# A change to a kernel

A Trainium2 kernel in Tile for eight cores. Each change is traced through the code before it is run; then its result is given, and at the end why.

## The inputs

From the reference program:

~~~python
kernel_name = 'mk_macaron_d1_jaxref_r8_2306fb'
~~~

The reference program's inputs, by name, type and shape, before any split over the cores:

~~~text
L0_attn_x: bfloat16 [1, 1024, 256]
L0_attn_w_qkv: bfloat16 [256, 768]
L0_attn_w_g: bfloat16 [256, 256]
L0_attn_w_proj: bfloat16 [256, 256]
L0_attn_gn_weight: bfloat16 [256]
L0_attn_gn_bias: bfloat16 [256]
L0_ffn_gate_w: bfloat16 [256, 768]
L0_ffn_up_w: bfloat16 [256, 768]
L0_ffn_down_w: bfloat16 [768, 256]
L0_ffn_gate_scale: bfloat16 [768]
L0_ffn_up_scale: bfloat16 [768]
L0_ffn_down_scale: bfloat16 [256]
~~~

## The kernel

This version passes the check below.

~~~python
import ml_dtypes
import numpy as np
import concourse.bass as bass
import concourse.tile as tile
from concourse import mybir
from concourse.libnrt import PhysicalAddress, get_dma_mask_from_physical, logical_to_physical_core_id
F32 = mybir.dt.float32
BF16 = mybir.dt.bfloat16
FP16 = mybir.dt.float16
I16 = mybir.dt.int16
ACTF = mybir.ActivationFunctionType
ALU = mybir.AluOpType
AX = mybir.AxisListType
ENG = mybir.EngineType
EPS = 1e-5
GROUPS = [list(range(8))]
SENDERS = [(1, 2), (3, 4, 5), (6, 7)]
def input_shard_spec():
    return {"L0_attn_x": (None, ("core_a", "core_b", "hbm"), None)}
def _core_tables():
    C, H, D, T = 256, 16, 16, 1024
    d = np.arange(C)
    j = d // 2
    dim_scale = (2.0 * j + 0.4 * C) / (1.4 * C)
    inv_freq = 1.0 / 10000.0 ** (2.0 * j / C)
    pos = np.arange(T, dtype=np.float64)[:, None]
    scale = dim_scale[None, :] ** (pos / 512.0)
    ang = inv_freq[None, :] * pos
    gamma = 1.0 - 2.0 ** (-5.0 - (d // D))
    dec = gamma[None, :] ** pos
    sgn = np.where(d % 2 == 0, -1.0, 1.0)[None, :]
    cos, sin = np.cos(ang) * scale, np.sin(ang) * scale * sgn
    qf, kf = dec * D ** -0.5, EPS / dec
    tab = np.concatenate([cos * kf, sin * kf, cos * qf, sin * qf], axis=1)
    earlier = np.zeros((8, 128, 7, 128))
    for r in range(8):
        for c in range(r):
            earlier[r, :, c] = np.eye(128)
    return tab.astype(ml_dtypes.bfloat16), earlier.reshape(8 * 128, 7 * 128).astype(ml_dtypes.bfloat16)
def _consts():
    p = np.arange(128)
    causal = (p[:, None] % 64 <= np.arange(64)[None, :]).astype(np.float64)
    same = (p[:, None] // 16 == p[None, :] // 16).astype(np.float64)
    pair = (p[:, None] // 32 == p[None, :] // 32).astype(np.float64)
    blk32 = ((p[:, None] % 32) // 16 == np.arange(32)[None, :] // 16).astype(np.float64)
    rest = np.concatenate([same, same / 16.0, pair, causal, blk32], axis=1)
    return np.eye(128).astype(ml_dtypes.bfloat16), rest.astype(ml_dtypes.bfloat16)
def kernel(tc, ins, outs):
    nc = tc.nc
    pid = nc.sync.partition_id()
    tab_np, earlier_np = _core_tables()
    id_np, rest_np = _consts()
    dram = dict(
        tab=nc.inline_tensor(tab_np, name="xpos_tab"),
        earlier=nc.inline_tensor(earlier_np, name="earlier_chunks"),
        ident=nc.inline_tensor(id_np, name="ident_mat"),
        rest=nc.inline_tensor(rest_np, name="const_mats"),
    )
    with (
        tc.sbuf_pool(name="sb", bufs=1) as sb,
        tc.psum_pool(name="ps", bufs=7) as ps,
        tc.psum_pool(name="pw", bufs=1) as pw,
        tc.manual_schedule(engines={ENG.PE, ENG.Activation, ENG.DVE, ENG.Pool, ENG.SP}),
    ):
        _body(tc, nc, ins, outs, pid, dram, sb, ps, pw)
def _body(tc, nc, ins, outs, pid, dram, sb, ps, pw):
    V, A, G, P, S = nc.vector, nc.scalar, nc.gpsimd, nc.tensor, nc.sync
    out = outs[0]
    x = ins["L0_attn_x"]
    def bank(shape, dt=F32, name="bank"):
        return ps.tile(shape, dt, tag="b", name=name)
    def t(shape, dt, name):
        return sb.tile(shape, dt, name=name)
    x_sb = t([128, 256], BF16, "x_sb")
    S.dma_start(out=x_sb[:], in_=x[0])
    ident = t([128, 128], BF16, "ident")
    A.dma_start(out=ident[:], in_=dram["ident"][:, :])
    wg_r = t([128, 2, 768], BF16, "wg_r")
    wu_r = t([128, 2, 768], BF16, "wu_r")
    wd_r = t([128, 6, 256], BF16, "wd_r")
    gview = ins["L0_ffn_gate_w"][:, :].rearrange("(k p) i -> p k i", p=128)
    uview = ins["L0_ffn_up_w"][:, :].rearrange("(k p) i -> p k i", p=128)
    dview = ins["L0_ffn_down_w"][:, :].rearrange("(k p) o -> p k o", p=128)
    for h in range(2):
        s = slice(h * 384, (h + 1) * 384)
        S.dma_start(out=wg_r[:, :, s], in_=gview[:, :, s])
        S.dma_start(out=wu_r[:, :, s], in_=uview[:, :, s])
    for h in range(2):
        S.dma_start(out=wd_r[:, 3 * h:3 * h + 3, :], in_=dview[:, 3 * h:3 * h + 3, :])
    gnv = t([6, 128], BF16, "gnv")
    S.dma_start(out=gnv[0:2, :], in_=ins["L0_attn_gn_weight"][:].rearrange("(a b) -> a b", b=128))
    S.dma_start(out=gnv[2:4, :], in_=ins["L0_attn_gn_bias"][:].rearrange("(a b) -> a b", b=128))
    wqkv = t([128, 2, 768], BF16, "wqkv")
    qview = ins["L0_attn_w_qkv"][:, :].rearrange("(k p) i -> p k i", p=128)
    S.dma_start(out=wqkv[:, :, 512:768], in_=qview[:, :, 512:768])
    S.dma_start(out=wqkv[:, :, 0:512], in_=qview[:, :, 0:512])
    wpr = t([128, 2, 256], BF16, "wpr")
    S.dma_start(out=wpr[:], in_=ins["L0_attn_w_proj"][:, :].rearrange("(k p) i -> p k i", p=128))
    tab = t([128, 4, 256], BF16, "tab")
    S.dma_start(out=tab[:], in_=dram["tab"][bass.ds(pid * 128, 128), :].rearrange("p (a c) -> p a c", a=4))
    cst = t([128, 480], BF16, "cst")
    S.dma_start(out=cst[:], in_=dram["rest"][:, :])
    same16, blk16, pair = (cst[:, 128 * i:128 * i + 128] for i in range(3))
    causal, blk32 = cst[:, 384:448], cst[:, 448:480]
    wgt = t([128, 2, 256], BF16, "wgt")
    S.dma_start(out=wgt[:], in_=ins["L0_attn_w_g"][:, :].rearrange("(k p) i -> p k i", p=128))
    gs_b = t([128, 768], BF16, "gs_b")
    S.dma_start(out=gs_b[:], in_=ins["L0_ffn_gate_scale"][:].unsqueeze(0).broadcast_to([128, 768]))
    ds_b = t([128, 256], BF16, "ds_b")
    S.dma_start(out=ds_b[:], in_=ins["L0_ffn_down_scale"][:].unsqueeze(0).broadcast_to([128, 256]))
    mci = t([128, 7, 128], BF16, "mci")
    S.dma_start(out=mci[:], in_=dram["earlier"][bass.ds(pid * 128, 128), :].rearrange("p (c t) -> p c t", c=7))
    epst = t([128, 1], F32, "epst")
    V.memset(epst[:], EPS)
    warm = t([128, 512], BF16, "warm")
    V.memset(warm[:], 0.0)
    def eps_matrix(value, name):
        hi = float(np.asarray(value / 64, ml_dtypes.bfloat16))
        m = t([128, 128], BF16, name)
        for i, part in enumerate((hi, value / 64 - hi)):
            G.memset(m[64 * i:64 * i + 64, :], part)
        return m
    A.preload_act_table_set("abs_reciprocal_sqrt_and_small")
    vec = t([12, 128], BF16, "vec")
    G.dma_start(out=vec[0:6, :], in_=ins["L0_ffn_gate_scale"][:].rearrange("(a b) -> a b", b=128))
    G.dma_start(out=vec[6:12, :], in_=ins["L0_ffn_up_scale"][:].rearrange("(a b) -> a b", b=128))
    G.dma_start(out=gnv[4:6, :], in_=ins["L0_ffn_down_scale"][:].rearrange("(a b) -> a b", b=128))
    phalf = t([128, 1], F32, "phalf")
    G.memset(phalf[:], 0.5)
    meanm = t([128, 128], BF16, "meanm")
    G.memset(meanm[:], 1.0 / 256)
    ones = t([128, 128], BF16, "ones")
    G.memset(ones[:], 1.0)
    v_eo = t([128, 544], BF16, "v_eo")
    V.memset(v_eo[:], 0.0)
    k_eo = t([128, 544], BF16, "k_eo")
    V.memset(k_eo[:], 0.0)
    eps1, eps2 = eps_matrix(EPS, "eps1"), eps_matrix(EPS * EPS, "eps2")
    allx = []
    for h, ranks in enumerate(SENDERS):
        a = t([128, len(ranks), 256], BF16, f"allx{h}")
        allx.append(a)
    for a in allx[:2]:
        G.memset(a[:], 0.0)
    wps = pw.tile([128, 512], F32, name="wps")
    def keep_warm(n, cols=512):
        for _ in range(n):
            P.matmul(wps[:, 0:cols], lhsT=warm[:, 0:128], rhs=warm[:, 0:cols], start=True, stop=True)
    def eo(tile_):
        v = tile_[:].rearrange("p (e x) -> p e x", e=2)[:, :, 0:256]
        return v.rearrange("p e (i z) -> p e i z", z=32)[:, :, :, 0:16]
    def by_parity(ap):
        return ap.rearrange("p (i e d) -> p e i d", e=2, d=16)
    Q0 = 2.0 ** -8 * (1 + 2.0 ** -13)
    BIG = 1.5 * 2.0 ** 30
    wg_q = t([128, 2, 768], FP16, "wg_q")
    wu_q = t([128, 2, 768], FP16, "wu_q")
    wd_q = t([128, 6, 256], FP16, "wd_q")
    def q1(dst, src, eng):
        if eng is A:
            A.mul(dst, src, Q0)
        elif eng is G:
            G.tensor_scalar(dst, src, Q0, 1.0, ALU.mult, ALU.mult)
        else:
            V.tensor_scalar(dst, src, Q0, None, ALU.mult)
    def q2(dst, eng=V):
        hi = dst.bitcast(I16)
        eng.tensor_scalar(hi, hi, BIG, BIG, ALU.add, ALU.subtract)
    h0, h1 = slice(0, 384), slice(384, 768)
    keep_warm(7)
    st1 = t([128, 6], F32, "st1")
    V.bn_stats(st1[:], x_sb[:])
    mv1 = t([128, 2], F32, "mv1")
    V.bn_aggr(mv1[:], st1[:])
    rs1 = t([128, 1], F32, "rs1")
    A.activation(rs1[:], mv1[:, 1:2], ACTF.Abs_reciprocal_sqrt, bias=epst[:])
    A.preload_act_table_set("silu_and_others")
    xc1 = t([128, 256], BF16, "xc1")
    V.tensor_scalar(xc1[:], x_sb[:], mv1[:, 0:1], None, ALU.subtract)
    xn1 = t([128, 256], BF16, "xn1")
    V.tensor_scalar(xn1[:], xc1[:], rs1[:], None, ALU.mult)
    def transposes(src, name):
        tp = bank([128, 2, 128], BF16, name)
        for m in range(2):
            P.transpose(tp[:, m, :], src[:, m * 128:(m + 1) * 128], ident[:])
        return tp
    q1(wg_q[:, :, h0], wg_r[:, :, h0], V)
    q2(wg_q[:, :, h0])
    xnp = transposes(xn1, "xnp")
    xT1 = t([128, 2, 128], BF16, "xT1")
    V.tensor_copy(xT1[:], xnp[:])
    vps = bank([128, 12], BF16, "vps")
    P.transpose(vps[:], vec[:], ident[:12, :12])
    xcp = transposes(xc1, "xcp")
    xcT = t([128, 2, 128], BF16, "xcT")
    A.copy(xcT[:], xcp[:])
    keep_warm(1, 128)
    def proj(i, w, xT, name):
        p = bank([128, 128], name=f"{name}{i}")
        for k in range(2):
            P.matmul(p[:], lhsT=w[:, k, i * 128:(i + 1) * 128], rhs=xT[:, k, :], start=k == 0, stop=k == 1)
        return p
    def act_gate(i, pg, sg):
        A.activation(sg[:, i, :], pg[:], ACTF.Silu, scale=vecs[:, i:i + 1])
    def fuse(i, pu, sg, fT):
        V.scalar_tensor_tensor(fT[:, i, :], pu[:], vecs[:, 6 + i:7 + i], sg[:, i, :], op0=ALU.mult, op1=ALU.mult)
    fT1 = t([128, 6, 128], BF16, "fT1")
    sg1 = t([128, 6, 128], BF16, "sg1")
    acc1 = bank([128, 2, 128], name="acc1")
    def down_T(i):
        for m in range(2):
            P.matmul(
                acc1[:, m, :], lhsT=wd_q[:, i, m * 128:(m + 1) * 128], rhs=fT1[:, i, :],
                start=i == 0 and m == 0, stop=i == 5 and m == 1,
            )
    d0, d1 = wd_q[:, 0:3, :], wd_q[:, 3:6, :]
    q1(wu_q[:, :, h0], wu_r[:, :, h0], V)
    vecs = t([128, 14], F32, "vecs")
    V.tensor_scalar(vecs[:, 0:12], vps[:], 256.0, None, ALU.mult)
    q2(wu_q[:, :, h0])
    q1(wg_q[:, :, h1], wg_r[:, :, h1], G)
    q1(wu_q[:, :, h1], wu_r[:, :, h1], V)
    q2(wg_q[:, :, h1])
    q1(d0, wd_r[:, 0:3, :], G)
    q1(d1, wd_r[:, 3:6, :], G)
    gps = bank([128, 6], BF16, "gps")
    gns = t([128, 4], F32, "gns")
    pus = t([128, 2, 128], BF16, "pus")
    pg = [proj(i, wg_q, xT1, "pg") for i in range(3)]
    for i in range(3):
        act_gate(i, pg[i], sg1)
    pu = [proj(i, wu_q, xT1, "pu") for i in range(3)]
    for j in (1, 2):
        A.mul(pus[:, j - 1, :], pu[j][:], vecs[:, 6 + j:7 + j])
    fuse(0, pu[0], sg1, fT1)
    q2(wu_q[:, :, h1])
    V.tensor_mul(fT1[:, 1:3, :], pus[:], sg1[:, 1:3, :])
    q2(d0)
    for i in range(3, 6):
        act_gate(i, proj(i, wg_q, xT1, "pg"), sg1)
        p = proj(i, wu_q, xT1, "pu")
        if i == 5:
            q2(d1)
        fuse(i, p, sg1, fT1)
    P.transpose(gps[:], gnv[:], ident[:6, :6])
    for i in range(6):
        down_T(i)
    A.copy(gns[:], gps[:, 0:4])
    A.mul(vecs[:, 12:14], gps[:, 4:6], 128.0)
    meanb = t([128, 256], BF16, "meanb")
    G.tensor_tensor(meanb[:], x_sb[:], xc1[:], op=ALU.subtract)
    G.memset(allx[2][:], 0.0)
    allu = t([128, 8, 64], BF16, "allu")
    exchange = tc.collective(replica_groups=GROUPS, shared_outs=[allu[:]], sems=1)
    cc = exchange.__enter__()
    (recv,) = cc.sems
    vw = wqkv[:, :, 512:768].rearrange("p k (h d) -> p k h d", d=16)
    vsum = t([128, 2, 16], F32, "vsum")
    vmean = t([128, 2, 16], F32, "vmean")
    def center_v(k):
        V.tensor_reduce(vsum[:, k], vw[:, k], axis=AX.X, op=ALU.add)
        G.tensor_scalar(vmean[:, k], vsum[:, k], -1.0 / 16, 1.0, ALU.mult, ALU.mult)
        G.tensor_tensor(vw[:, k], vw[:, k], vmean[:, k].unsqueeze(2).broadcast_to([128, 16, 16]), op=ALU.add)
    center_v(0)
    dsh = t([128, 256], BF16, "dsh")
    wds = t([128, 6, 256], BF16, "wds")
    wg2 = t([128, 2, 768], BF16, "wg2")
    gs2 = t([128, 768], BF16, "gs2")
    def fold(j):
        k, h = j % 2, slice(384 * (j // 2), 384 * (j // 2) + 384)
        G.tensor_tensor(wg2[:, k, h], wg_q[:, k, h], gs2[:, h], op=ALU.mult)
    def scale_down(i):
        V.scalar_tensor_tensor(
            wds[:, i, :], wd_q[:, i, :], vecs[:, 6 + i:7 + i], dsh[:], op0=ALU.mult, op1=ALU.mult
        )
    wprw = t([128, 2, 256], BF16, "wprw")
    wprb = t([128, 2, 256], BF16, "wprb")
    wcw = t([128, 2, 256], BF16, "wcw")
    wcb = t([128, 2, 256], BF16, "wcb")
    A.mul(wprw[:, 0, :], wpr[:, 0, :], gns[:, 0:1])
    wtp = bank([128, 2, 256], BF16, "wtp")
    for m in range(2):
        for k in range(2):
            P.transpose(wtp[:, m, k * 128:(k + 1) * 128], wpr[:, k, m * 128:(m + 1) * 128], ident[:])
    wprT = t([128, 2, 256], BF16, "wprT")
    A.copy(wprT[:], wtp[:])
    A.mul(wprw[:, 1, :], wpr[:, 1, :], gns[:, 1:2])
    xa = t([128, 2, 128], BF16, "xa")
    for m in range(2):
        V.scalar_tensor_tensor(
            xa[:, m, :], acc1[:, m, :], vecs[:, 12 + m:13 + m], xcT[:, m, :], op0=ALU.mult, op1=ALU.add
        )
    vcol = bank([128, 1], name="vcol")
    P.matmul(vcol[:], lhsT=eps2[:], rhs=ones[:, 0:1], start=True, stop=False)
    mps = bank([128, 128], name="mps")
    for m in range(2):
        P.matmul(mps[:], lhsT=meanm[:], rhs=xa[:, m, :], start=m == 0, stop=m == 1)
    center_v(1)
    keep_warm(1)
    xT2 = t([128, 2, 128], BF16, "xT2")
    for m in range(2):
        V.tensor_tensor(xT2[:, m], xa[:, m], mps[:], op=ALU.subtract)
    pmp = bank([128, 2], name="pmp")
    for k in range(2):
        for m in range(2):
            P.matmul(
                pmp[:, k:k + 1], lhsT=wprT[:, m, k * 128:(k + 1) * 128], rhs=meanm[:, 0:1],
                start=k == 0 and m == 0, stop=k == 1 and m == 1,
            )
    pmean = t([128, 2], F32, "pmean")
    A.copy(pmean[:], pmp[:])
    def center_proj(dst, k, c):
        V.tensor_scalar(
            dst[:, k, :], wpr[:, k, :], pmean[:, k:k + 1], gns[:, c:c + 1], ALU.subtract, ALU.mult
        )
    center_proj(wcw, 0, 0)
    kp = bank([128, 256], name="kp")
    for k in range(2):
        P.matmul(kp[:], lhsT=xT2[:, k, :], rhs=wqkv[:, k, 256:512], start=k == 0, stop=k == 1)
    sqe = t([128, 2, 128], BF16, "sqe")
    A.activation(sqe[:], xT2[:], ACTF.Square, scale=float((EPS / 256) ** 0.5))
    qp = bank([128, 256], name="qp")
    for k in range(2):
        P.matmul(qp[:], lhsT=xT2[:, k, :], rhs=wqkv[:, k, 0:256], start=k == 0, stop=k == 1)
    for k in range(2):
        P.matmul(vcol[:], lhsT=sqe[:, k, :], rhs=ones[:, 0:1], start=False, stop=k == 1)
    vp = bank([128, 256], name="vp")
    for k in range(2):
        P.matmul(vp[:], lhsT=xT2[:, k, :], rhs=wqkv[:, k, 512:768], start=k == 0, stop=k == 1)
    def swapped(ap):
        return ap.rearrange("p (a two) -> p a two", two=2)[:, :, ::-1]
    def pairs(ap):
        return ap.rearrange("p (a two) -> p a two", two=2)
    q_sb = t([128, 256], BF16, "q_sb")
    A.copy(q_sb[:], qp[:])
    gp = bank([128, 256], name="gp")
    for k in range(2):
        P.matmul(gp[:], lhsT=xT2[:, k, :], rhs=wgt[:, k, :], start=k == 0, stop=k == 1)
    keep_warm(1)
    kt1 = t([128, 256], BF16, "kt1")
    kt2 = t([128, 256], BF16, "kt2")
    V.tensor_mul(kt1[:], kp[:], tab[:, 0, :])
    rsq2 = t([128, 1], F32, "rsq2")
    V.reciprocal(rsq2[:], vcol[:])
    V.tensor_mul(pairs(kt2[:]), swapped(kp[:]), pairs(tab[:, 1, :]))
    rs2 = t([128, 1], F32, "rs2")
    G.tensor_scalar(dsh[:], ds_b[:], 128.0, 1.0, ALU.mult, ALU.mult)
    G.tensor_tensor(rs2[:], rsq2[:], phalf[:], op=ALU.pow)
    G.tensor_scalar(rs2[:], rs2[:], EPS ** 0.5, 1.0, ALU.mult, ALU.mult)
    qt1 = t([128, 256], BF16, "qt1")
    qt2 = t([128, 256], BF16, "qt2")
    V.tensor_mul(qt1[:], q_sb[:], tab[:, 2, :])
    V.tensor_add(eo(k_eo), by_parity(kt1[:]), by_parity(kt2[:]))
    A.mul(eo(v_eo), by_parity(vp[:]), rsq2[:])
    sgr = t([128, 256], BF16, "sgr")
    A.activation(sgr[:], gp[:], ACTF.Silu, scale=rs2[:])
    A.preload_act_table_set("abs_reciprocal_sqrt_and_small")
    def state(dst, rows):
        for i in range(4):
            for m in range(2):
                for e in range(2):
                    o = m * 128 + 32 * i
                    P.matmul(
                        dst[32 * i:32 * i + 32, m, :], lhsT=k_eo[rows, e * 256 + o:e * 256 + o + 32],
                        rhs=v_eo[rows, e * 256 + o:e * 256 + o + 32], start=e == 0, stop=e == 1,
                    )
    up = bank([128, 2, 32], name="up")
    state(up, slice(0, 128))
    ktp = bank([128, 2, 2, 128], BF16, "ktp")
    for e in range(2):
        for m in range(2):
            P.transpose(ktp[:, e, m, :], k_eo[:, e * 256 + m * 128:e * 256 + (m + 1) * 128], ident[:])
    ua = bank([128, 2, 32], name="ua")
    state(ua, slice(0, 64))
    V.tensor_mul(pairs(qt2[:]), swapped(q_sb[:]), pairs(tab[:, 3, :]))
    qrow = t([128, 256], BF16, "qrow")
    V.tensor_add(qrow[:], qt1[:], qt2[:])
    ub = t([128, 64], BF16, "ub")
    V.tensor_copy(ub[:].rearrange("p (m d) -> p m d", m=2), up[:])
    keT = t([128, 2, 2, 128], BF16, "keT")
    V.tensor_copy(keT[:], ktp[:])
    inc = cc.remote_dma_broadcast_einops(allu[:], ub[:], remote_sem=recv, repeat="R p f -> S p R f")
    cc.wait_inc(recv, inc, acquire=[allu[:]])
    exchange.__exit__(None, None, None)
    G.tensor_scalar(gs2[:], gs_b[:], 256.0, 1.0, ALU.mult, ALU.mult)
    uas = t([128, 2, 32], BF16, "uas")
    pbu = t([128, 2, 128], BF16, "pbu")
    qtp = transposes(qrow, "qtp")
    qT = t([128, 2, 128], BF16, "qT")
    V.tensor_copy(qT[:], qtp[:])
    V.tensor_copy(uas[:], ua[:])
    for m in range(2):
        G.tensor_tensor(
            pbu[:, m, :].rearrange("p (j d) -> p j d", j=4),
            uas[:, m, :].unsqueeze(1).broadcast_to([128, 4, 32]),
            same16.rearrange("p (j d) -> p j d", j=4), op=ALU.mult,
        )
    sgp = transposes(sgr, "sgp")
    sgT = t([128, 2, 128], BF16, "sgT")
    V.tensor_copy(sgT[:], sgp[:])
    center_proj(wcb, 0, 2)
    halves = [slice(0, 64), slice(64, 128)]
    var = [None, None]
    def variance_eps(h):
        var[h] = bank([128, 2, 64], name=f"var{h}")
        P.matmul(var[h][:], lhsT=eps2[:], rhs=ones[:], start=True, stop=False)
        for k in range(2):
            P.matmul(
                var[h][:], lhsT=ones[:], rhs=sqe[:, k, halves[h]].unsqueeze(1).broadcast_to([128, 2, 64]),
                start=False, stop=False,
            )
    variance_eps(0)
    variance_eps(1)
    scs = []
    for i in range(4):
        r = slice(32 * i, 32 * i + 32)
        sc = bank([128, 4, 64], name=f"sc{i}")
        for h in halves:
            for m in range(2):
                for e in range(2):
                    P.matmul(sc[h, 2 * m + e, :], lhsT=keT[r, e, m, h], rhs=qT[r, m, h], start=True, stop=True)
        scs.append(sc)
    cb = causal.unsqueeze(1).broadcast_to([128, 4, 64])
    scm = [t([128, 4, 64], BF16, f"scm{i}") for i in range(4)]
    scr = [None] + [t([128, 4, 64], BF16, f"scr{i}") for i in (1, 2, 3)]
    V.tensor_mul(scm[0][:], scs[0][:], cb)
    for i in (2, 1, 3):
        A.copy(scr[i][:], scs[i][:])
    for k in range(2):
        A.mul(wprb[:, k, :], wpr[:, k, :], gns[:, 2 + k:3 + k])
    G.tensor_tensor(scm[2][:], scr[2][:], cb, op=ALU.mult)
    fold(0)
    fold(1)
    fold(2)
    fold(3)
    gather = tc.collective(replica_groups=GROUPS, shared_outs=[a[:] for a in allx], sems=len(SENDERS))
    cc = gather.__enter__()
    wd5 = t([128, 256], BF16, "wd5")
    G.tensor_tensor(wd5[:], wd_q[:, 5, :], dsh[:], op=ALU.mult)
    G.tensor_scalar(wds[:, 5, :], wd5[:], vecs[:, 11:12], 1.0, ALU.mult, ALU.mult)
    pp = bank([128, 2, 32], name="pp")
    for c in range(7):
        P.matmul(pp[:], lhsT=mci[:, c, :], rhs=allu[:, c, :], start=c == 0, stop=c == 6)
    pb = t([128, 2, 128], BF16, "pb")
    V.tensor_mul(
        pb[:].rearrange("p m (j d) -> p m j d", j=4),
        pp[:].unsqueeze(2).broadcast_to([128, 2, 4, 32]),
        pair.rearrange("p (j d) -> p j d", j=4).unsqueeze(1).broadcast_to([128, 2, 4, 32]),
    )
    for i in (1, 3):
        V.tensor_mul(scm[i][:], scr[i][:], cb)
    center_proj(wcb, 1, 3)
    center_proj(wcw, 1, 1)
    def y_local(i, stop):
        for m in range(2):
            for e in range(2):
                o = m * 128 + 32 * i
                for h, rows in enumerate(halves):
                    P.matmul(
                        ys[h][32 * i:32 * i + 32, m, :], lhsT=v_eo[rows, e * 256 + o:e * 256 + o + 32],
                        rhs=scm[i][rows, 2 * m + e, :], start=False, stop=stop and m == 1 and e == 1,
                    )
    ys = [bank([128, 2, 64], name=f"y{h}") for h in range(2)]
    for h in range(2):
        for m in range(2):
            P.matmul(ys[h][:, m, :], lhsT=pb[:, m, :], rhs=qT[:, m, halves[h]], start=m == 0, stop=False)
    for m in range(2):
        P.matmul(ys[1][:, m, :], lhsT=pbu[:, m, :], rhs=qT[:, m, halves[1]], start=False, stop=False)
    for i in (0, 1, 2, 3):
        y_local(i, stop=True)
    x2T = bank([128, 2, 128], name="x2T")
    P.matmul(x2T[:], lhsT=ident[:], rhs=xT2[:], start=True, stop=False)
    ysq = [t([128, 2, 64], BF16, f"ysq{h}") for h in range(2)]
    ysw = [t([128, 2, 64], BF16, f"ysw{h}") for h in range(2)]
    for h, rows in enumerate(halves):
        A.activation(ysq[h][:], ys[h][:], ACTF.Square)
    for h, rows in enumerate(halves):
        V.tensor_mul(ysw[h][:], ys[h][:], sgT[:, :, rows])
    accR = [bank([128, 128], name=f"accR{c}") for c in range(2)]
    def rows_add(lhsT, w, stop=False):
        for c in range(2):
            P.matmul(accR[c][:], lhsT=lhsT, rhs=w[:, c * 128:(c + 1) * 128], start=False, stop=stop)
    def cols_add(w, rhs, rows=slice(0, 128), stop=False):
        for k in range(2):
            for m in range(2):
                P.matmul(
                    x2T[:, m, rows], lhsT=w[:, k, m * 128:(m + 1) * 128], rhs=rhs[:, k, :],
                    start=False, stop=stop and m == 1 and k == 1,
                )
    for c in range(2):
        P.matmul(accR[c][:], lhsT=xa[:, c, :], rhs=ident[:], start=True, stop=False)
        P.matmul(accR[c][:], lhsT=ident[:], rhs=meanb[:, c * 128:(c + 1) * 128], start=False, stop=False)
    for h in range(2):
        P.matmul(var[h][:], lhsT=blk16, rhs=ysq[h][:], start=False, stop=True)
    cols_add(wcb, sgT)
    for k in range(2):
        rows_add(sgT[:, k, :], wprb[:, k, :])
    rsg = [t([128, 2, 64], BF16, f"rsg{h}") for h in range(2)]
    og = [t([128, 2, 64], BF16, f"og{h}") for h in range(2)]
    for h in range(2):
        A.activation(rsg[h][:], var[h][:], ACTF.Abs_reciprocal_sqrt)
    for h in range(2):
        V.tensor_mul(og[h][:], ysw[h][:], rsg[h][:])
    scale_down(0)
    scale_down(1)
    for h, rows in enumerate(halves):
        cols_add(wcw, og[h], rows, stop=h == 1)
    var3 = [bank([128, 64], name=f"var3{h}") for h in range(2)]
    for h in range(2):
        P.matmul(var3[h][:], lhsT=eps1[:], rhs=ones[:, 0:64], start=True, stop=False)
    sq3 = [t([128, 2, 64], BF16, f"sq3{h}") for h in range(2)]
    for h, rows in enumerate(halves):
        A.activation(sq3[h][:], x2T[:, :, rows], ACTF.Square, scale=1.0 / 16)
    for h in range(2):
        for k in range(2):
            P.matmul(var3[h][:], lhsT=ones[:], rhs=sq3[h][:, k, :], start=False, stop=k == 1)
    for h, rows in enumerate(halves):
        for k in range(2):
            for c in range(2):
                P.matmul(
                    accR[c][rows, :], lhsT=og[h][:, k, :], rhs=wprw[:, k, c * 128:(c + 1) * 128],
                    start=False, stop=False,
                )
    rs3 = [t([128, 64], BF16, f"rs3{h}") for h in range(2)]
    for h in range(2):
        A.activation(rs3[h][:], var3[h][:], ACTF.Abs_reciprocal_sqrt)
    A.preload_act_table_set("silu_and_others")
    xT3 = t([128, 2, 128], BF16, "xT3")
    for h, rows in enumerate(halves):
        V.tensor_mul(xT3[:, :, rows], x2T[:, :, rows], rs3[h][:].unsqueeze(1).broadcast_to([128, 2, 64]))
    for i in (2, 3, 4):
        scale_down(i)
    fT2 = t([128, 6, 128], BF16, "fT2")
    sg2 = t([128, 6, 128], BF16, "sg2")
    PAIRS = [slice(2 * j, 2 * j + 2) for j in range(3)]
    def pair_proj(j, w, name):
        p = bank([128, 2, 128], name=f"{name}{j}")
        for i in range(2):
            c = slice(256 * j + 128 * i, 256 * j + 128 * i + 128)
            for k in range(2):
                P.matmul(p[:, i, :], lhsT=w[:, k, c], rhs=xT3[:, k, :], start=k == 0, stop=k == 1)
        return p
    def pair_gate(j, p):
        A.activation(sg2[:, PAIRS[j], :], p[:], ACTF.Silu)
    def pair_fuse(j, p):
        V.tensor_mul(fT2[:, PAIRS[j], :], p[:], sg2[:, PAIRS[j], :])
    def single_proj(i, w, dst):
        for k in range(2):
            P.matmul(dst, lhsT=w[:, k, i * 128:(i + 1) * 128], rhs=xT3[:, k, :], start=k == 0, stop=k == 1)
        return dst
    for j in range(2):
        pair_gate(j, pair_proj(j, wg2, "f2pg"))
    for j in range(2):
        pair_fuse(j, pair_proj(j, wu_q, "f2pu"))
    for i in (4, 5):
        p = single_proj(i, wg2, bank([128, 128], name=f"f2pg_{i}")[:])
        A.activation(sg2[:, i, :], p, ACTF.Silu)
    for i in (4, 5):
        p = single_proj(i, wu_q, bank([128, 128], name=f"f2pu_{i}")[:] if i == 4 else wps[:, 0:128])
        V.tensor_mul(fT2[:, i, :], p, sg2[:, i, :])
    for i in range(6):
        rows_add(fT2[:, i, :], wds[:, i, :], stop=i == 5)
    fin = t([128, 256], BF16, "fin")
    A.copy(fin[:, 0:128], accR[0][:])
    V.tensor_copy(fin[:, 128:256], accR[1][:])
    S.dma_start(out=out[0, 0:128, :], in_=fin[:])
    for arm in tc.SwitchCoreId([ENG.Pool], n=256):
        rank = arm.logical % 8
        first = arm.logical - rank
        def phys(r):
            return logical_to_physical_core_id(first + r, arm.node_id_4, trn_type="TRN2")
        def mask(r):
            return get_dma_mask_from_physical(phys(r), phys(0))
        if rank == 0:
            cc.wait_entry_barrier(synchronizes=[a[:] for a in allx])
            for h, ranks in enumerate(SENDERS):
                total = sum(bin(mask(r)).count("1") for r in ranks)
                cc.wait_inc(cc.sems[h], total, acquire=[allx[h][:]])
        else:
            pa = PhysicalAddress.from_phys(phys(0), node_id=arm.node_id_4)
            for h, ranks in enumerate(SENDERS):
                if rank in ranks:
                    cc.remote_dma(
                        allx[h][:, rank - ranks[0], :], fin[:], remote_sem=cc.sems[h], pid=pa.pnc,
                        routing_id=pa.rid, dma_engine_mask=mask(rank),
                    )
    gather.__exit__(None, None, None)
    for h, ranks in enumerate(SENDERS):
        rows = slice(128 * ranks[0], 128 * ranks[-1] + 128)
        S.dma_start(out=out[0, rows, :].rearrange("(r p) f -> p r f", p=128), in_=allx[h][:])
~~~

## The check

Each version is built for the chip and then run in the instruction-level simulator with its race detector on. The run must end, and the outputs must be finite and agree with the reference within bounds. A version can fail by a data race, a semaphore race, a deadlock, NaN or inf, wrong values, a read of memory that it has not written, or a refusal by the build. The simulator fills memory that was never written with NaN and refuses most reads of bytes that still belong to an earlier tile. Tile gives a tile its slot at its first write; tiles of one tag take their slots in the order in which the code first writes them, while other ready work may be reordered; a deadlock over slots is found when the kernel is built. The race detector takes semaphore waits and drains, with what follows from them, as order. Queue order serves between TensorE's matmuls and transposes, except in the row-tile case below; on another engine it does not order a compute instruction's write after an earlier compute instruction's read, whatever the distance. It also counts as data races, when nothing orders them, two engines on one PSUM bank and 32-partition quadrant, reads included; two matmuls from different row tiles of one tiling mode into one bank and quadrant; and two Pool instructions in which different Q7 cores both read or both write the same 16 partitions, the cores being counted from each operand's start partition. A wait on an engine's compute instruction covers its earlier compute instructions. Most reads of SBUF or PSUM bytes last written under another tensor's name are refused, padding included.

## Change 1, to the kernel above

~~~diff
--- before.py
+++ after.py
@@ -14,7 +14,7 @@
 ENG = mybir.EngineType
 EPS = 1e-5
 GROUPS = [list(range(8))]
-SENDERS = [(1, 2), (3, 4, 5), (6, 7)]
+SENDERS = [(1, 2), (3, 4), (5, 6), (7,)]
 def input_shard_spec():
     return {"L0_attn_x": (None, ("core_a", "core_b", "hbm"), None)}
 def _core_tables():
@@ -222,7 +222,7 @@
     q1(wu_q[:, :, h1], wu_r[:, :, h1], V)
     q2(wg_q[:, :, h1])
     q1(d0, wd_r[:, 0:3, :], G)
-    q1(d1, wd_r[:, 3:6, :], G)
+    q1(wd_q[:, 3:5, :], wd_r[:, 3:5, :], G)
     gps = bank([128, 6], BF16, "gps")
     gns = t([128, 4], F32, "gns")
     pus = t([128, 2, 128], BF16, "pus")
@@ -239,7 +239,9 @@
     for i in range(3, 6):
         act_gate(i, proj(i, wg_q, xT1, "pg"), sg1)
         p = proj(i, wu_q, xT1, "pu")
-        if i == 5:
+        if i == 3:
+            q1(wd_q[:, 5, :], wd_r[:, 5, :], A)
+        if i == 4:
             q2(d1)
         fuse(i, p, sg1, fT1)
     P.transpose(gps[:], gnv[:], ident[:6, :6])
~~~

### Trace

1. Hunks in order.
   - Hunk 1: `SENDERS` goes from three groups to four: (1,2), (3,4), (5,6), (7,). It drives the `allx{h}` tiles, `sems=len(SENDERS)` (3 to 4), the remote sends, the waits, and the final stores.
   - Hunk 2: the Pool scaling of `d1` now covers `wd_q[:, 3:5, :]`, [128,2,256] FP16.
   - Hunk 3: at i == 3 ScalarE scales `wd_q[:, 5, :]`. `q2(d1)` moves from i == 5 to i == 4.

2. Shapes of `allx`. The loop gives `allx0`, `allx1`, `allx2` as [128,2,256] BF16, 1024 B per partition each, and `allx3` as [128,1,256], 512 B. The total is 3584 B, against 1024 + 1536 + 1024 = 3584 B before. SBUF use does not grow.

3. Who writes each receive tile locally? `for a in allx[:2]: G.memset(a[:], 0.0)` covers indices 0 and 1. `G.memset(allx[2][:], 0.0)` covers index 2. With three groups these two places covered every tile. With four, index 3 has no memset, and no other line writes `allx[3]` outside the collective.

4. Can the remote traffic write `allx3`? In the switch, rank 7 meets `if rank in ranks` at h = 3 and sends `fin` to `allx[3][:, 0, :]` on `phys(0)`. Those 128 × 256 elements land in rank 0's SBUF and fill all of its `allx3`. Ranks 1 to 6 send to indices 0, 0, 1, 1, 2, 2. None of these sends targets any core other than rank 0, so on ranks 1 to 7 nothing ever lands in `allx3`.

5. Is `allx3` read on those ranks? The last loop stands outside the switch: `S.dma_start(out=out[0, rows, :]..., in_=allx[h][:])`. All eight cores run it. At h = 3, rows = 896:1024, giving a [128,1,256] view that matches. Ranks 1 to 7 therefore read 512 B per partition that nothing has written.

6. Could `shared_outs=[a[:] for a in allx]` count as the write? It declares the destination of remote traffic and moves no data. `allu` has no memset either, but `remote_dma_broadcast_einops(allu[:], ub[:], ...)` fills it on every core, slot by slot, before the acquire. `allx3` has no such writer off rank 0. Each sb tile has its own name with bufs=1, so the bytes are fresh rather than an earlier tile's; never-written memory is what is met.

7. Semaphores and rank 0. Indices run 0 to 3 in `cc.sems[h]`, each waited for the sum of mask bits of its ranks: two ranks for h = 0, 1, 2 and one for h = 3. Senders increment the same h. `wait_entry_barrier` covers all four tiles. Ranks 1 to 7 are each in exactly one group, and `rank - ranks[0]` is 0 or 1, or 0 for rank 7, so it stays in bounds. Counts meet their waits.

8. `wd_q` coverage. Pool writes blocks 0:3, then 3:5; ScalarE writes block 5. `q2(d1)` reads and writes 3:6. In code order ScalarE's `q1` at i == 3 precedes `q2` at i == 4, so Tile orders both producers ahead of it. The readers `down_T(3..5)` and later `scale_down` and `wd5` come afterwards. No block is missed.

9. Is the ScalarE operand legal and the value the same? `A.mul(dst, src, Q0)` reads BF16 SBUF and writes FP16 SBUF. The Trainium skill, in ScalarE: Activation LUTs, says this engine computes in FP32 and can multiply by a constant; the product before the FP16 rounding is the same as Pool's. `Copy`-like work sits in every table set, so the preloaded silu set can stay.

10. Does the moved work form a cycle? ScalarE runs gate 3, the new multiply, then gate 4. The multiply waits only on the `wd_r` DMA. VectorE runs fuse 3, `q2(d1)`, then fuse 4; `q2` waits on Pool and ScalarE, and neither needs fuse 4 to reach those instructions. Bank allocation order under tag "b" is unchanged: pg, pu per trip. PE waits for banks freed by earlier gates and fuses. No cycle appears.

11. Weighing. The scaling change holds up. The fault is the fourth receive tile: on ranks 1 to 7 the closing store at h = 3 reads `allx3`, never written there, on every schedule. The same fact could surface as NaN in those cores' output rows 896:1024, but the unwritten read comes first. The forecast is a refused or flagged read of unwritten memory.

Verdict before the run: it reads memory that it has not written, or goes out of bounds (chance of passing: 5 in 100).

### Result

The version read memory that it had not written, or went out of bounds.

~~~text
concourse.bass_interp.WorkerFailure: Worker process crashed during simulation: 2 (exit code 1), 3 (exit code 1)
Worker 2 raised RuntimeError: Attempt to read data for sbuf tensor allx3_168 (id: 33) accessed memory that's uninitialized
(The other workers' errors are in this exception's `raised`, and on stderr.)
~~~

## Trying a fix

Steps 3 to 5 found this fault: the message's allx3_168 is the tile `allx3` that they name. Workers 2 and 3 are reported; the others' errors are not printed. A repair can give every tile of `allx` a local write, so the late memset should cover `allx[2:]`.

~~~diff
--- before.py
+++ after.py
@@ -252,5 +252,6 @@
     meanb = t([128, 256], BF16, "meanb")
     G.tensor_tensor(meanb[:], x_sb[:], xc1[:], op=ALU.subtract)
-    G.memset(allx[2][:], 0.0)
+    for a in allx[2:]:
+        G.memset(a[:], 0.0)
     allu = t([128, 8, 64], BF16, "allu")
     exchange = tc.collective(replica_groups=GROUPS, shared_outs=[allu[:]], sems=1)
~~~

The two memset loops now cover all four tiles, so ranks 1 to 7 store zeros for rows 896:1024, as they do for the other sent rows. The new memset spans all 128 partitions from the same start as its neighbours and precedes the collective whose entry barrier names `allx3`. No space is added. The remaining risk is a fault of the fourth semaphore or of the moved `wd_q` work that the unwritten read hid; both look sound. Chance of passing: 90 in 100.

The patched version passed the check.

The run confirms that the patch cures the fault: `allx3` now has a local write on each core before the last store, and the rest of the change passes in the simulator; the patched version was not run on a chip. No part of the change is given up; the price is one more Pool memset ahead of the collectives. Widening the first loop to all of `allx` would give `allx3` a local write too, though that was not run. Only ranks 1 to 7 need the new write, since rank 7's send fills `allx3` on rank 0.

## Why change 1 failed

The deciding rule is the checker's: memory never written holds NaN, and most reads of it are refused, a store's read of its tile among them. Before the change three groups made three receive tiles, and the two memset places together zeroed all of them on every core.

For a chip the memset only changes leftover bytes into zeros. Neither is the layer's result, yet the passing version stores those zeros on ranks 1 to 7 and agrees with the reference, so those rows there are evidently not compared. By the code, likely only the checker objects; no chip run exists.

The trace in hindsight. The forecast was right, and steps 3 to 5 decided it. The recount holds: 3 × 1024 + 512 = 3584 bytes, equal to 1024 + 1536 + 1024, and 7 × 128 = 896 for the first row of the last store. The result settles step 6's doubt: for the simulator's check of reads, `shared_outs` does not count as a write. The patched version passes in the simulator with the `wd_q` split, the earlier `q2(d1)` and the fourth semaphore slot together; no run tested them one by one, and agreement within bounds does not show step 9's equal products bit for bit. Step 7's equality of counts rested on mask bits that are not printed, though sender and receiver use the same `mask`.

To carry over. When a list that sizes receive tiles grows, check every hard-coded slice or index over those tiles, and ask on each core that reads a tile, not only on the receiving core, which line writes it first.
